# A change to a kernel

A Trainium2 kernel in raw Bass. Each change is traced through the code before it is run; then its result is given, and at the end why.

## The inputs

From the reference program:

~~~python
kernel_name = 'mk_sandwich_d2_jaxref_r8_966fe1'
~~~

The reference program's inputs, by name, type and shape:

~~~text
L0_attn_hidden_states: float32 [2, 512, 512]
L0_attn_W_in: float32 [2048, 512]
L0_attn_conv_w: float32 [1024, 4]
L0_attn_conv_b: float32 [1024]
L0_attn_W_x: float32 [64, 1024]
L0_attn_W_dt: float32 [1024, 32]
L0_attn_b_dt: float32 [1024]
L0_attn_A_log: float32 [1024, 16]
L0_attn_D: float32 [1024]
L0_attn_W_out: float32 [512, 1024]
L0_ffn_gate_qweight: int32 [64, 1376]
L0_ffn_gate_scales: float16 [4, 1376]
L0_ffn_gate_zeros: int32 [4, 172]
L0_ffn_up_qweight: int32 [64, 1376]
L0_ffn_up_scales: float16 [4, 1376]
L0_ffn_up_zeros: int32 [4, 172]
L0_ffn_down_qweight: int32 [172, 512]
L0_ffn_down_scales: float16 [11, 512]
L0_ffn_down_zeros: int32 [11, 64]
L1_attn_Wq: float32 [512, 16, 32]
L1_attn_bq: float32 [16, 32]
L1_attn_Wk: float32 [512, 16, 1]
L1_attn_bk: float32 [16, 1]
L1_attn_Wv: float32 [512, 16, 1]
L1_attn_bv: float32 [16, 1]
L1_ffn_gate_w: float32 [512, 8]
L1_ffn_up_w: float32 [512, 1024]
L1_ffn_down_w: float32 [1024, 512]
L1_ffn_fc1_w: float32 [512, 256]
L1_ffn_fc2_w: float32 [256, 512]
L1_ffn_expert_w: float32 [256, 256]
L1_ffn_ln_gamma: float32 [512]
L1_ffn_ln_beta: float32 [512]
~~~

## The kernel

This version passes the check below. Parts that the changes do not touch are left out, as marked.

~~~python
import numpy as np
import concourse.bass as bass
from concourse import mybir
from contextlib import ExitStack
F32 = mybir.dt.float32
F16 = mybir.dt.float16
F32R = mybir.dt.float32r
I32 = mybir.dt.int32
ALU = mybir.AluOpType
ACT = mybir.ActivationFunctionType
AX = mybir.AxisListType
P = 128
NB = 2
L = 512
NT = L // P
H = 512
KH = H // P
DIN = 1024
DC = DIN // P
NS = 16
R = 32
KCONV = 4
INTER = 1376
IC = -(-INTER // P)
IPAD = IC * P
DH = 16
NH = 32
# ... lines 28 to 42 stand in the diff
        if c == 0 and n in (8, 9, 12, 13):
# ... lines 44 to 65 stand in the diff
    items += [("tr", "ffn", 0, t) for t in range(NT)]
    items += [("out", 1, t) for t in range(NT)]
    for i in range(IC):
        items += [("g", 0, i), ("u", 0, i)]
        if i == IC - 1:
            items += [("tr", "ffn", 1, t) for t in range(NT)]
    for i in range(IC):
        items += [("g", 1, i), ("u", 1, i)]
        if i == 4:
            items += [("tr", "att", 0, t) for t in range(NT)]
        if i == 5:
            items += [("qkv", 0)]
        if i == 9:
            items += [("tr", "moe", 0, t) for t in range(NT)]
    for b in range(NB):
        items += [("logits", b)]
        items += [("fc1", b, m) for m in range(LAT)]
        items += [("exp", b, m) for m in range(LAT)]
        items += [("routed", b, t) for t in range(NT)]
        for i in range(MI):
            items += [("up", b, i)]
            if b == 0 and i == 2:
                items += [("tr", "att", 1, t) for t in range(NT)]
            if b == 0 and i == 3:
                items += [("qkv", 1)]
            if b == 0 and i == MI - 1:
                items += [("tr", "moe", 1, t) for t in range(NT)]
    return {item: n for n, item in enumerate(items)}
def ln_order():
    groups = [("ssm", 0), ("ssm", 1), ("out", 0), ("ffn", 0), ("out", 1), ("ffn", 1)]
    for b in range(NB):
        groups += [("ffn16", b), ("att", b), ("atto", b), ("moe", b)]
    for b in range(NB):
        groups += [("moei", b, t) for t in range(NT)] + [("moeo", b, t) for t in range(NT)]
    return {g: n for n, g in enumerate(groups)}
def build(nc, x_in, ident_in, meanmat_in, shift_in, shifts_in, w_in, conv_in, par_in, alog_in, wx_in, wdt_in,
# ... lines 102 to 107 stand in the diff
    for item in WORK:
        if item[0] == "tr":
            XN[item[1:]] = len(XN)
    NSTEP = DC * NS
    bc_dram = nc.dram_tensor("bc_scratch", [NB, 2 * NS, L], F32).ap()
    zgu_dram = nc.dram_tensor("zgu_scratch", [2 * KH, IPAD], F32).ap()
    zd_dram = nc.dram_tensor("zd_scratch", [IC, H], F32).ap()
    with ExitStack() as ctx:
        def sem(name):
            return ctx.enter_context(nc.semaphore(name))
        KB = 1024
        arena = ctx.enter_context(nc.sbuf_tensor("arena", [P, 207 * KB // 4], F32))
        base = nc.sbuf_base - 207 * KB
        def at(name, kb, shape, dt=F32):
            return nc.alloc_sbuf_tensor_at(name, [P, *shape], dt, offset=base + int(kb * KB))
        x = at("x", 0, [NB * NT, H])
# ... lines 124 to 130 stand in the diff
        rstd = at("rstd", 18.5, [NG, NT])
        top8 = at("top8", 19, [NB, NT, 8])
        rw = at("rw", 19.25, [NB, NT])
        m16 = at("m16", 19.375, [NB, NT, 2], F16)
        ve16 = at("ve16", 19.5, [NB, NT, 2], F16)
        wx = at("wx", 20, [DC, 64])
        wdt = at("wdt", 22, [DIN])
        par = at("par", 26, [3, DC])
        convw = at("convw", 26.125, [DC, KCONV])
        aneg = at("aneg", 26.25, [DC, NS])
        w_x = at("w_x", 27, [KH, DIN])
        w_g = at("w_g", 43, [KH, DIN])
        wout = at("wout", 27, [DC, H])
        bc = at("bc", 59, [2 * NS, L])
        u = at("u", 123, [DC, L])
        dtv = at("dtv", 139, [DC, L])
        g = at("g", 155, [DC, L])
        sp = at("sp", 171, [DC, L])
        ssm = at("ssm", 171, [L])
        sq = at("sq", 173, [L])
        rr = at("rr", 175, [L])
        dbu = at("dbu", 171, [2, 2, L])
        hc = at("hc", 179, [HCS, L])
        xT = at("xT", 187, [KH, L])
        xn = at("xn", 195, [2, H])
        cacc = at("cacc", 199, [2, L])
        du = at("du", 203, [2, L])
        ssmn = at("ssmn", 203, [L])
# ... lines 159 to 204 left out
        on = at("on", 154.5, [NT, DH])
# ... lines 206 to 210 left out
                           at(f"w_{name}_lo", kb, shape, F32R))
        xm_hi = [at("xm_hi0", 187, [KH, L], F32R), at("xm_hi1", 105, [KH, L], F32R)]
        xm_lo = [at("xm_lo0", 171, [KH, L], F32R), at("xm_lo1", 113, [KH, L], F32R)]
        h1 = at("h1", 27, [2, L])
        h2 = at("h2", 31, [2, L])
        h2_hi = at("h2_hi", 121, [2, L], F32R)
        h2_lo = at("h2_lo", 75, [2, L], F32R)
        lat_hi = at("lat_hi", 195, [LAT, L], F32R)
        lat_lo = at("lat_lo", 199, [LAT, L], F32R)
        eo_hi = at("eo_hi", 97, [LAT, L], F32R)
        eo_lo = at("eo_lo", 101, [LAT, L], F32R)
# ... lines 222 to 227 stand in the diff
        ld_wx = [sem(f"ld_wx{k}") for k in range(KH)]
        ld_wg = sem("ld_wg")
        ld_ssmw = sem("ld_ssmw")
        ld_wout = sem("ld_wout")
        ld_bc = [[sem(f"ld_bc{b}_{n}") for n in range(4)] for b in range(NB)]
        ld_stage = [sem(f"ld_stage{s}") for s in range(3)]
        ld_att = sem("ld_att")
        ld_moe = [sem(f"ld_moe{n}") for n in range(3)]
        bc_stored = sem("bc_stored")
        z_stored = sem("z_stored")
        x_stored = sem("x_stored")
# ... lines 239 to 245 stand in the diff
        xn_ready = sem("xn_ready")
# ... lines 247 to 254 stand in the diff
        eps_ready = sem("eps_ready")
        exp_done = sem("exp_done")
        bmul_done = sem("bmul_done")
        scan_done = sem("scan_done")
        cmul_done = sem("cmul_done")
        ysum_done = sem("ysum_done")
        y_taken = sem("y_taken")
        yg_done = sem("yg_done")
        gate_done = sem("gate_done")
        out_done = sem("out_done")
        q_done = sem("q_done")
# ... lines 266 to 281 left out
        xmhi_done = sem("xmhi_done")
        lhi_done = sem("lhi_done")
        h2_done = sem("h2_done")
        h2hi_done = sem("h2hi_done")
        h2lo_done = sem("h2lo_done")
        down_done = sem("down_done")
        yn_done = sem("yn_done")
        moe_used = sem("moe_used")
        ym_done = sem("ym_done")
        x_done = sem("x_done")
        dve_chain = sem("dve_chain")
# ... lines 293 to 306 stand in the diff
                sp_.dma_start(dst, src).then_inc(s, 16)
            load(x[:, 0:NT, :], x_in[0:L, :].rearrange("(t p) n -> p t n", p=P), ld_x[0])
            load(ident[:], ident_in, ld_const)
            load(meanmat[0:64, :], meanmat_in, ld_const)
            load(shift[:], shift_in, ld_const)
            load(convw[:], conv_in.rearrange("p (c k) -> p c k", c=DC), ld_const)
            load(par[:], par_in.rearrange("p (c k) -> p c k", c=3), ld_const)
            load(aneg[:], alog_in.rearrange("p (c k) -> p c k", c=DC), ld_const)
            for k in range(KH):
                load(w_x[:, k, :], w_in[k * P:(k + 1) * P, 0:DIN], ld_wx[k])
            load(wx[:], wx_in.rearrange("p (c k) -> p c k", c=DC), ld_ssmw)
# ... lines 318 to 324 left out
            load(w_g[:], w_in[:, DIN:2 * DIN].rearrange("(k p) n -> p k n", p=P), ld_wg)
# ... lines 326 to 329 left out
            for b in range(NB):
# ... lines 331 to 333 left out
                sp_.wait_ge(ssmn_ready, b + 1)
                sp_.dma_start(bc_dram[b], ssmn[R:R + 2 * NS, :]).then_inc(bc_stored, 16)
                sp_.wait_ge(bc_stored, 16 * (b + 1))
                if b:
                    sp_.wait_ge(cmul_done, NSTEP)
                for n in range(4):
                    for h in range(2):
                        a = h * NS + n * 4
                        load(bc[:, a:a + 4, :], bc_dram[b:b + 1, a:a + 4, :].broadcast_to([P, 4, L]), ld_bc[b][n])
# ... lines 343 to 356 left out
            sp_.wait_ge(ysum_done, NB * NSTEP)
            stage(0)
            sp_.wait_ge(yg_done, NB * DC)
# ... lines 360 to 381 left out
            load(moe_w["fc2"][0][:], fc2_in.rearrange("(k p) n -> p k n", p=P), ld_moe[0])
            sp_.wait_ge(whi_done, 2 * IC)
            sp_.wait_ge(wlo_gu, IC)
            sp_.wait_ge(wlo_d, IC)
            load(moe_w["up"][0][:], up_in.rearrange("(k p) n -> p k n", p=P), ld_moe[1])
            sp_.wait_ge(ffn_used, IC + 8)
            load(moe_w["down"][0][:], down_in.rearrange("(k p) n -> p k n", p=P), ld_moe[2])
            for n in range(NB * NT):
                sp_.wait_ge(x_done, n + 1)
                sp_.dma_start(out[n * P:(n + 1) * P, :], x[:, n, :]).then_inc(x_stored, 16)
            sp_.wait_ge(x_stored, 16 * NB * NT)
# ... lines 393 to 400 stand in the diff
                pe.wait_ge(xn_ready, XN[item[1:]] + 1)
                n = XN[item[1:]] % 2
                for k in range(KH):
                    last = pe.transpose(bank(item)[:, k * P:(k + 1) * P], src[:, n, k * P:(k + 1) * P], ident[:])
                last.then_inc(work_ready, 1)
            def product(item, parts, rows=P, cols=slice(0, L)):
                for n, (lhsT, rhs) in enumerate(parts):
                    last = pe.matmul(bank(item)[0:rows, cols], lhsT, rhs, start=(n == 0), stop=(n == len(parts) - 1))
                return last
            def halves(w_hi, w_lo, v_hi, v_lo):
                return [(w_hi, v_hi), (w_lo, v_hi), (w_hi, v_lo)]
# ... lines 412 to 416 left out
            def ssm_part(b, c):
                pe.wait_ge(u_ready, b * DC + c + 1)
                last = pe.matmul(psum[0:64, SSM_BANK, :], wx[:, c, :], u[:, c, :], start=(c == 0), stop=(c == DC - 1))
                if c == DC - 1:
                    last.then_inc(ssm_ready, 1)
            def gate_part(b, c):
                item = ("gate", b, c)
                start(item)
                product(item, [(w_g[:, k, c * P:(c + 1) * P], xT[:, k, :]) for k in range(KH)])\
                    .then_inc(work_ready, 1)
# ... lines 427 to 431 left out
            def qkv_part(b):
                pe.wait_ge(ld_att, 16 * 7)
                pe.wait_ge(wq_done, 2)
                for t in range(NT):
                    wait_taken(pe, ("tr", "att", b, t))
# ... lines 437 to 442 left out
            for t in range(NT):
                turn("ssm", 0, t, xn)
            for t in range(NT):
                wait_taken(pe, ("tr", "ssm", 0, t))
            for k in range(KH):
                pe.wait_ge(ld_wx[k], 16)
            for c in range(DC):
                x_part(0, c)
                if c == 2:
                    pe.wait_ge(ld_ssmw, 32)
                if c >= 2:
# ... lines 454 to 471 stand in the diff
                    out_part(0, 0)
                pe.wait_ge(ssmn_ready, b + 1)
                for c in range(DC):
                    item = ("dt", b, c)
                    start(item)
# ... lines 477 to 483 stand in the diff
                        out_part(0, t)
                for c in range(DC):
                    for n in range(NS):
                        k = (b * DC + c) * NS + n
                        for item in side_work(b, c, n):
                            if item[0] == "gate":
                                gate_part(*item[1:])
                            if item[0] == "tr":
                                turn(*item[1:], xn)
                            if item[0] == "x":
                                for t in range(NT):
                                    wait_taken(pe, ("tr", "ssm", 1, t))
                                x_part(*item[1:])
                            if item[0] == "ssm":
# ... lines 498 to 502 left out
                        pe.wait_ge(cmul_done, k + 1)
                        pe.matmul(psum[:, Y_BANK, :], ident[:], hc[:, k % HCS, :], start=(n == 0),
                                  stop=(n == NS - 1)).then_inc(ysum_done, 1)
            for t in range(NT):
                turn("ffn", 0, t, xnc)
            pe.wait_ge(yg_done, NB * DC)
            for t in range(NT):
                out_part(1, t)
            for b in range(NB):
                for t in range(NT):
                    wait_taken(pe, ("tr", "ffn", b, t))
                def down(i):
# ... lines 515 to 518 left out
                    if i == 0:
                        if b == 0:
                            pe.wait_ge(y_taken, NB * DC)
                        else:
                            pe.wait_ge(y16_done, NT)
                    for t in range(NT):
                        cols = slice(t * P, (t + 1) * P)
                        for n, (v, w) in enumerate(halves(it_hi[:, k % 2, cols], it_lo[:, k % 2, cols],
                                                          d_hi[:, i, :], d_lo[:, i, :])):
                            last = pe.matmul(psum[:, t, :], v, w, start=(i == 0 and n == 0),
                                             stop=(i == IC - 1 and n == 2))
                    last.then_inc(ffn_used, 1)
                for i in range(IC):
# ... lines 532 to 546 left out
                    if b == 0 and i == IC - 1:
                        for t in range(NT):
                            turn("ffn", 1, t, xnc)
# ... lines 550 to 564 left out
            for b in range(NB):
                for t in range(NT):
                    wait_taken(pe, ("tr", "moe", b, t))
# ... lines 568 to 605 left out
                def moe_down(i):
                    k = b * MI + i
                    pe.wait_ge(h2lo_done, k + 1)
                    if i == 0:
                        mw_ready(3, MI)
                        pe.wait_ge(y16_done, NB * NT)
                        if b:
                            pe.wait_ge(ym_done, NT * b)
                    for t in range(NT):
                        tok = slice(t * P, (t + 1) * P)
                        for n, (v, w) in enumerate(halves(h2_hi[:, k % 2, tok], h2_lo[:, k % 2, tok],
                                                          moe_w["down"][1][:, i, :], moe_w["down"][2][:, i, :])):
                            last = pe.matmul(psum[:, t, :], v, w, start=(i == 0 and n == 0),
# ... lines 619 to 643 left out
        def _(dve):
            n_chain = [0]
            def link(ins):
                n_chain[0] += 1
                ins.then_inc(dve_chain, 1)
                dve.wait_ge(dve_chain, n_chain[0])
            def stats(group, tiles):
# ... lines 651 to 653 left out
                link(last)
# ... lines 655 to 658 left out
            def inv_std(group, tiles):
                n = LN[group]
                dve.wait_ge(std_ready, n + 1)
                link(dve.reciprocal(rstd[:, n, 0:tiles], std[:, n, 0:tiles]))
            def mean_of(group, j):
                return mv[:, LN[group], j, 0:1]
            def rstd_of(group, j):
                return rstd[:, LN[group], j:j + 1]
            def x_tiles(b):
                return [x[:, b * NT + t, :] for t in range(NT)]
            def norm_tile(layer, b, t, dst):
                n = XN[(layer, b, t)]
                if n >= 2:
                    back = [k for k, v in XN.items() if v == n - 2][0]
                    wait_work(dve, ("tr",) + back)
                dve.tensor_scalar(dst[:, n % 2, :], x[:, b * NT + t, :], mean_of((layer, b), t),
# ... lines 675 to 686 stand in the diff
                                                    ALU.mult, ALU.add)
                    if j < KCONV - 1:
                        link(last)
                last.then_inc(taken_sem(item), 1)
            def times_c(k):
                b, n = k // NSTEP, k % NS
                dve.wait_ge(scan_done, k + 1)
                if n % 4 == 0 and k % NSTEP < NS:
# ... lines 695 to 701 stand in the diff
                dve.wait_ge(ysum_done, NS * (k + 1))
                dve.scalar_tensor_tensor(u[:, c, :], u[:, c, :], par[:, 2, c:c + 1], psum[:, Y_BANK, :],
                                         ALU.mult, ALU.add).then_inc(y_taken, 1)
            def keep_gate(c):
                item = ("gate", 0, c)
                wait_work(dve, item)
                dve.tensor_copy(g[:, c, :], bank(item)).then_inc(taken_sem(item), 1)
            def times_gate(b, c):
                k = b * DC + c
                dve.wait_ge(y_taken, k + 1)
                if b == 0:
                    dve.wait_ge(gate_done, c + 1)
                else:
                    wait_taken(dve, ("gate", b, c))
                dve.tensor_tensor(g[:, c, :], g[:, c, :], u[:, c, :], ALU.mult).then_inc(yg_done, 1)
            def take_out(b, t):
                item = ("out", b, t)
                wait_work(dve, item)
                dve.tensor_copy(obuf[b][:, t, :], bank(item)).then_inc(taken_sem(item), 1)
            def out_add(b):
                group = ("out", b)
                for t in range(NT):
                    link(dve.tensor_scalar(obuf[b][:, t, :], obuf[b][:, t, :], mean_of(group, t),
                                           rstd_of(group, t), ALU.subtract, ALU.mult))
# ... lines 726 to 732 stand in the diff
            inv_std(("ssm", 0), NT)
            for t in range(NT):
                norm_tile("ssm", 0, t, xn)
            dve.wait_ge(ld_z, 16 * 5)
            for words, rows, width, scales, raw, done in ((zr, 2 * KH, IPAD, zs, zi, zo), (zdr, IC, H, zds, zdi, zdo)):
                n = width // 8
                link(dve.tensor_tensor(raw[0:rows, :].rearrange("p (a b) -> p a b", b=8),
                                       words[0:rows, :].unsqueeze(2).broadcast_to([rows, n, 8]),
                                       shifts[0:rows, :].unsqueeze(1).broadcast_to([rows, n, 8]),
                                       ALU.logical_shift_right))
                link(dve.tensor_scalar(raw[0:rows, :], raw[0:rows, :], 15, None, ALU.bitwise_and))
                dve.scalar_tensor_tensor(done[0:rows, :], raw[0:rows, :], 1.0, scales[0:rows, :], ALU.add,
                                         ALU.mult).then_inc(z_done, 1)
            for c in range(DC):
                conv(0, c)
# ... lines 748 to 765 stand in the diff
                    item = ("dt", b, c)
                    wait_work(dve, item)
# ... lines 768 to 773 stand in the diff
                    dve.wait_ge(sp_ready, 3 * b + h + 1)
# ... lines 775 to 782 stand in the diff
                for c in range(DC):
                    for n in range(NS):
# ... lines 785 to 791 stand in the diff
                            times_c(k - 1)
                        if c and n == 1:
                            plus_d(b, c - 1)
                        if b == 0:
                            if c and n == 2:
# ... lines 797 to 802 stand in the diff
                            if c == 0 and n == 6:
                                inv_std(("ssm", 1), NT)
# ... lines 805 to 811 stand in the diff
                                    wait_taken(dve, ("out", 0, t))
                                stats(("out", 0), [obuf[0][:, t, :] for t in range(NT)])
                            if c == 1 and n == 12:
                                inv_std(("out", 0), NT)
                                out_add(0)
                            if c == 3 and n == 5:
                                stats(("ffn", 0), x_tiles(0))
                            if c == 4 and n == 10:
                                inv_std(("ffn", 0), NT)
                            if c >= 3 and c % 2 and n == 12:
                                times_gate(1, c - 3)
                                times_gate(1, c - 2)
                times_c((b + 1) * NSTEP - 1)
# ... lines 825 to 830 left out
            def unpack(i):
# ... lines 832 to 835 left out
                link(dve.tensor_scalar(q_d[s][:], q_d[s][:], shift[:, 0:1], 15, ALU.logical_shift_right,
                                       ALU.bitwise_and))
                dve.tensor_tensor(w_gu[s][:], q_gu[s][:], s_gu[s][:], ALU.mult).then_inc(q_done, 1)
                dve.tensor_tensor(w_d[s][:], q_d[s][:], s_d[s][:], ALU.mult).then_inc(q_done, 1)
# ... lines 840 to 842 left out
            def low_turned(b):
                for t in range(NT):
                    item = ("tr", "ffn", b, t)
                    cols = slice(t * P, (t + 1) * P)
                    dve.wait_ge(xhi_done, NT * b + t + 1)
                    dve.tensor_tensor(xf_lo[b][:, :, cols], bank(item).rearrange("p (k t) -> p k t", k=KH),
                                      xf_hi[b][:, :, cols], ALU.subtract).then_inc(taken_sem(item), 1)
            def low_moe(b):
                for t in range(NT):
                    item = ("tr", "moe", b, t)
                    cols = slice(t * P, (t + 1) * P)
                    dve.wait_ge(xmhi_done, NT * b + t + 1)
                    dve.tensor_tensor(xm_lo[b][:, :, cols], bank(item).rearrange("p (k t) -> p k t", k=KH),
                                      xm_hi[b][:, :, cols].bitcast(F32), ALU.subtract).then_inc(taken_sem(item), 1)
            def ffn_inner(b, i):
# ... lines 858 to 862 left out
                dve.tensor_tensor(it[:, k % 2, :], sg[:, k % 2, :], bank(("u", b, i)), ALU.mult)\
                    .then_inc(taken_sem(("u", b, i)), 1)
# ... lines 865 to 870 left out
            def ffn_stats16(b):
# ... lines 872 to 875 left out
                link(last)
                for t in range(NT):
                    last = dve.bn_aggr(mv[:, n, t, :], bst[:, t, :])
                link(last)
                link(dve.tensor_copy(m16[:, b, :, :], mv[:, n, :, :]))
                dve.tensor_scalar(ve16[:, b, :, 0], m16[:, b, :, 1], EPS16, None, ALU.add).then_inc(stats_ready, 1)
            def ffn_inv16(b):
                n = LN[("ffn16", b)]
                dve.wait_ge(std_ready, n + 1)
                link(dve.reciprocal(rstd[:, n, :], ve16[:, b, :, 1]))
            def ffn_add16(b, t):
                n = LN[("ffn16", b)]
                link(dve.tensor_scalar(d16[:], y16[:, t, :], m16[:, b, t, 0:1], None, ALU.subtract))
                link(dve.tensor_scalar(n16[:], d16[:], rstd[:, n, t:t + 1], None, ALU.mult))
                link(dve.tensor_tensor(x[:, b * NT + t, :], x[:, b * NT + t, :], n16[:], ALU.add))
            full = [P, NT, DH, DH]
            def att_scores(b):
                item = ("qkv", b)
                wait_work(dve, item)
                dve.tensor_tensor(qkv[:], bank(item)[:, 0:NT * QKV].rearrange("p (a b) -> p a b", a=NT),
                                  bqkv[:].unsqueeze(1).broadcast_to([P, NT, QKV]), ALU.add)\
                    .then_inc(taken_sem(item), 1)
# ... lines 898 to 900 left out
                link(dve.tensor_tensor(sc[:], q_b, k_b, ALU.mult))
                link(dve.tensor_reduce(smax[:], sc[:], AX.X, ALU.max))
                dve.tensor_tensor(sc[:], sc[:], smax[:].unsqueeze(3).broadcast_to(full), ALU.subtract)\
                    .then_inc(s_ready, 1)
            def att_values(b):
                v_b = qkv[:, :, 2 * DH:].unsqueeze(2).broadcast_to(full)
                dve.wait_ge(p_ready, b + 1)
                dve.tensor_reduce(den[:], pr[:], AX.X, ALU.add)
                link(dve.tensor_tensor(sc[:], pr[:], v_b, ALU.mult))
                dve.tensor_reduce(num[:], sc[:], AX.X, ALU.add)
                link(dve.reciprocal(den[:], den[:]))
                link(dve.tensor_tensor(num[:], num[:], den[:], ALU.mult))
                stats(("atto", b), [num[:, t, :] for t in range(NT)])
            def att_add(b):
                group = ("atto", b)
                inv_std(group, NT)
                for t in range(NT):
                    last = dve.tensor_scalar(on[:, t, :], num[:, t, :], mean_of(group, t), rstd_of(group, t),
                                             ALU.subtract, ALU.mult)
                link(last)
                for t in range(NT):
                    x3 = x[:, b * NT + t, :].rearrange("p (d h) -> p d h", d=DH)
                    last = dve.tensor_tensor(x3, x3, on[:, t, :].unsqueeze(2).broadcast_to([P, DH, NH]), ALU.add)
                link(last)
            def between(b, i):
# ... lines 926 to 949 left out
            for t in range(NT):
                norm_tile("ffn", 0, t, xnc)
# ... lines 952 to 956 left out
            for i in range(IC):
# ... lines 958 to 965 left out
                if i == 2:
                    stats(("ffn", 1), x_tiles(1))
# ... lines 968 to 971 left out
                if i == 3:
                    inv_std(("ffn", 1), NT)
                if i == 7:
                    dve.wait_ge(ld_att, 16 * 7)
                    dve.tensor_reduce(wqkv[:, :, 0:DH], wqraw[:], AX.X, ALU.add).then_inc(wq_done, 1)
                    dve.tensor_reduce(bqkv[:, 0:DH], bqraw[:], AX.X, ALU.add).then_inc(wq_done, 1)
                if i == IC - 3:
                    norm_tile("ffn", 1, 0, xnc)
                    norm_tile("ffn", 1, 1, xnc)
            norm_tile("ffn", 1, 2, xnc)
            norm_tile("ffn", 1, 3, xnc)
            low_turned(1)
            for i in range(IC):
                ffn_inner(1, i)
                between(0, i)
# ... lines 987 to 994 left out
            def route(b):
                item = ("logits", b)
                wait_work(dve, item)
                for t in range(NT):
                    last = dve.max(top8[:, b, t, :], bank(item)[:, t * NE:(t + 1) * NE])
                last.then_inc(taken_sem(item), 1)
                wait_taken(dve, item)
                dve.tensor_tensor(rw[:, b, :], top8[:, b, :, 0], top8[:, b, :, 1], ALU.add).then_inc(rw_ready, 1)
            def low_latent(b, name, hi, lo):
                for m in range(LAT):
                    item = (name, b, m)
                    dve.wait_ge(lhi_done, 2 * LAT * b + LAT * (name == "exp") + m + 1)
                    dve.tensor_tensor(lo[:, m, :], bank(item), hi[:, m, :].bitcast(F32), ALU.subtract)\
                        .then_inc(taken_sem(item), 1)
# ... lines 1009 to 1013 left out
            def moe_sum(b):
                for t in range(NT):
# ... lines 1016 to 1018 left out
                    dve.tensor_tensor(y, psum[:, t, :], y, ALU.add).then_inc(ym_done, 1)
                    dve.wait_ge(ym_done, NT * b + t + 1)
                    stats(("moei", b, t), [y])
            def moe_affine(b):
                for t in range(NT):
# ... lines 1024 to 1026 left out
                    link(dve.scalar_tensor_tensor(y, y, mean_of(group, 0), gam[:], ALU.subtract, ALU.mult))
                    link(dve.scalar_tensor_tensor(y, y, rstd_of(group, 0), bet[:], ALU.mult, ALU.add))
                    stats(("moeo", b, t), [y])
            def moe_norm(b):
                for t in range(NT):
# ... lines 1032 to 1034 left out
                    dve.tensor_scalar(y, y, mean_of(group, 0), rstd_of(group, 0), ALU.subtract, ALU.mult)\
                        .then_inc(yn_done, 1)
            route(0)
            between(1, 0)
            low_latent(0, "fc1", lat_hi, lat_lo)
            low_latent(0, "exp", eo_hi, eo_lo)
            between(1, 1)
            between(1, 2)
            for i in range(MI):
                h2_low(0, i)
                if i in (0, 1):
                    between(1, i + 3)
                if i in (3, 4, 5):
                    between(1, i + 2)
# ... lines 1049 to 1069 left out
        def _(act):
            def root(group, tiles):
                n = LN[group]
                act.wait_ge(stats_ready, n + 1)
                act.activation(std[:, n, 0:tiles], mv[:, n, 0:tiles, 1], ACT.Sqrt, bias=epst[:, 0:1])\
                    .then_inc(std_ready, 1)
            def root16(b):
                act.wait_ge(stats_ready, LN[("ffn16", b)] + 1)
                act.activation(ve16[:, b, :, 1], ve16[:, b, :, 0], ACT.Sqrt).then_inc(std_ready, 1)
            def take_turned(layer, b, t, dst):
                item = ("tr", layer, b, t)
                wait_work(act, item)
                act.copy(dst[:, :, t * P:(t + 1) * P], bank(item).rearrange("p (k t) -> p k t", k=KH))\
                    .then_inc(taken_sem(item), 1)
            def silu_gate(b, c):
                item = ("gate", b, c)
                if b == 0:
                    wait_taken(act, item)
                    act.activation(g[:, c, :], g[:, c, :], ACT.Silu).then_inc(gate_done, 1)
                else:
                    wait_work(act, item)
# ... lines 1091 to 1096 stand in the diff
                    act.wait_ge(yg_done, c + 1)
                act.activation(u[:, c, :], cacc[:, c % 2, :], ACT.Silu).then_inc(u_ready, 1)
            def take_out(b, t):
# ... lines 1100 to 1117 stand in the diff
                    act.wait_ge(act_chain, 1)
                    act.mul(aneg[:], aneg[:], -1.0).then_inc(a_ready, 1)
                n0 = 1 + b * (DC + 1)
                act.wait_ge(ssmn_ready, b + 1)
                for c in range(DC):
                    wait_taken(act, ("dt", b, c))
                    act.activation(sp[:, c, :], dtv[:, c, :], ACT.Abs).then_inc(act_chain, 1)
                act.wait_ge(act_chain, n0 + DC)
                act.activation(sp[:], sp[:], ACT.Exp, scale=-1.0).then_inc(act_chain, 1)
                act.wait_ge(act_chain, n0 + DC + 1)
                for part in SP_PARTS:
                    act.activation(sp[:, part, :], sp[:, part, :], ACT.Ln, bias=1.0).then_inc(sp_ready, 1)
                act.wait_ge(a_ready, 1)
                for c in range(DC):
                    act.wait_ge(dt_ready, 3 * b + (c > 1) + (c > 3) + 1)
                    for n in range(NS):
# ... lines 1134 to 1146 stand in the diff
                                take_turned("ssm", 1, n - 10, xT)
                            if c == 0 and n in (14, 15):
                                take_turned("ssm", 1, n - 12, xT)
                        else:
                            if c == 1 and n == 8:
                                root(("out", 0), NT)
                            if c == 3 and n == 8:
                                root(("ffn", 0), NT)
                            if c % 2 and n == 12:
                                silu_gate(1, c - 1)
                                silu_gate(1, c)
# ... lines 1158 to 1163 left out
            def high_turned(b):
                for t in range(NT):
                    item = ("tr", "ffn", b, t)
                    wait_work(act, item)
                    act.copy(xf_hi[b][:, :, t * P:(t + 1) * P], bank(item).rearrange("p (k t) -> p k t", k=KH))\
                        .then_inc(xhi_done, 1)
            def high_moe(b):
                for t in range(NT):
                    item = ("tr", "moe", b, t)
                    wait_work(act, item)
                    act.copy(xm_hi[b][:, :, t * P:(t + 1) * P], bank(item).rearrange("p (k t) -> p k t", k=KH))\
# ... lines 1175 to 1184 left out
            def ffn_silu(k):
                b, i = divmod(k, IC)
# ... lines 1187 to 1190 left out
                act.activation(sg[:, k % 2, :], bank(item), ACT.Silu).then_inc(taken_sem(item), 1)
            def ffn_high(k):
                b, i = divmod(k, IC)
# ... lines 1194 to 1197 left out
            def take16(b):
                act.wait_ge(ffn_used, IC * (b + 1))
                for t in range(NT):
                    act.copy(y16[:, t, :], psum[:, t, :]).then_inc(y16_done, 1)
            def att_exp(b):
                act.wait_ge(s_ready, b + 1)
                act.activation(pr[:], sc[:], ACT.Exp, scale=float(DH) ** -0.5).then_inc(p_ready, 1)
# ... lines 1205 to 1211 left out
            for k in range(NB * IC):
                b, i = divmod(k, IC)
# ... lines 1214 to 1223 left out
                if k == 2:
                    root(("ffn", 1), NT)
# ... lines 1226 to 1250 left out
            def relu(b, i):
# ... lines 1252 to 1256 left out
                act.activation(h1[:, k % 2, :], bank(item), ACT.Relu).then_inc(taken_sem(item), 1)
            def h2_high(b, i):
# ... lines 1259 to 1262 left out
                elif b:
                    act.wait_ge(down_done, NT * b)
                act.copy(h2_hi[:, k % 2, :], h2[:, k % 2, :]).then_inc(h2hi_done, 1)
            def high_latent(b, name, hi):
                for m in range(LAT):
                    item = (name, b, m)
                    wait_work(act, item)
                    act.copy(hi[:, m, :], bank(item)).then_inc(lhi_done, 1)
            for b in range(NB):
# ... lines 1272 to 1281 left out
                for t in range(NT):
                    item = ("routed", b, t)
                    wait_work(act, item)
                    act.activation(rt[b][:, t, :], bank(item), ACT.Identity, scale=rw[:, b, t:t + 1])\
                        .then_inc(taken_sem(item), 1)
                for i in range(MI):
# ... lines 1288 to 1300 left out
                            root(("moe", 1), NT)
                        if i == 7:
                            high_moe(1)
                    elif i == 0:
                        for t in range(NT):
                            root(("moeo", 0, t), 1)
            for name in ("moei", "moeo"):
                for t in range(NT):
                    root((name, 1, t), 1)
        @block.gpsimd
        def _(pool):
            n_chain = 0
            for b in range(NB):
                for c in range(DC):
                    pool.wait_ge(dt_ready, 3 * b + (3 if c >= 4 else 2))
                    if c == 0:
                        pool.wait_ge(bc_stored, 16 * (b + 1))
                    pool.tensor_tensor(du[:, c % 2, :], dtv[:, c, :], u[:, c, :], ALU.mult).then_inc(pool_chain, 1)
                    n_chain += 1
                    pool.wait_ge(pool_chain, n_chain)
                    for p in range(NS // 2):
                        k = (b * DC + c) * NS // 2 + p
                        if k >= 2:
                            pool.wait_ge(scan_done, 2 * (k - 1))
                        if c == 0 and p % 2 == 0:
                            pool.wait_ge(ld_bc[b][p // 2], 32)
                        pool.tensor_tensor(dbu[:, k % 2, :, :],
                                           du[:, c % 2, :].unsqueeze(1).broadcast_to([P, 2, L]),
                                           bc[:, 2 * p:2 * p + 2, :], ALU.mult).then_inc(bmul_done, 1)
# ... lines 1330 to 1341 left out
            def add_out(b):
                for t in range(NT):
                    k = b * NT + t
                    pool.wait_ge(yn_done, k + 1)
                    pool.tensor_tensor(x[:, k, :], x[:, k, :], rt[b][:, t, :], ALU.add).then_inc(x_done, 1)
# ... lines 1347 to 1354 left out
            for b in range(NB):
                for i in range(MI):
# ... lines 1357 to 1360 left out
                    pool.tensor_tensor(h2[:, k % 2, :], h1[:, k % 2, :], h1[:, k % 2, :], ALU.mult)\
# ... lines 1362 to 1365 left out
def kernel(**inputs):
# ... lines 1367 to 1380 left out
    for a, e in ((0, R), (R, R + NS), (R + NS, R + 2 * NS)):
# ... lines 1382 to 1390 left out
    arrays = {
        "x_in": arr("L0_attn_hidden_states").reshape(NB * L, H),
# ... lines 1393 to 1428 left out
    args["out"] = nc.dram_tensor("out", [NB * L, H], F32, kind="ExternalOutput").ap()
    build(nc, **args)
    r = _run(nc, [arrays], core_ids=[0])
    return r.results[0]["out"].reshape(NB, L, H)
~~~

## The check

Each version is built for the chip and then run in the instruction-level simulator with its race detector on. The run must end, and the outputs must be finite and agree with the reference within bounds. A version can fail by a data race, a semaphore race, a deadlock, NaN or inf, wrong values, a read of memory that it has not written, or a refusal by the build. The simulator fills memory that was never written with NaN and refuses most reads of bytes that still belong to an earlier tile.

## Change 1, to the kernel above

~~~diff
--- before.py
+++ after.py
@@ -28,15 +28,14 @@
 QKV = 3 * DH
 MI = 1024 // P
 LAT = 256 // P
-RING = 3
 NE = 8
-SLOTS = 3
+SLOTS = 4
 HCS = 4
 EPS = 1e-5
 EPS16 = float(np.float16(1e-5))
 EPS_RMS = 1e-6
-X_AT = [(0, 15)] + [(c, 5) for c in range(1, DC)]
-CONV_AT = [(1, 3)] + [(c, 8) for c in range(1, DC)]
+X_AT = [(0, 15)] + [(c, 4) for c in range(1, DC)]
+CONV_AT = [(1, 4)] + [(c, 8) for c in range(1, DC)]
 SP_PARTS = [slice(0, 2), slice(2, 4), slice(4, DC)]
 def side_work(b, c, n):
     if b == 0:
@@ -44,22 +43,22 @@
             return [("tr", "ssm", 1, (8, 9, 12, 13).index(n))]
         return [("x", 1, k) for k in range(DC) if (c, n) == X_AT[k]] + \
             [("ssm", 1, k) for k in range(DC - 1) if (c, n) == (k + 1, 12)]
-    if n == 4:
+    if c == 0 and n == 3:
+        return [("out", 0, NT - 1)]
+    if n == (4 if c % 2 else 10):
         return [("gate", 1, c)]
-    if c == 0 and n == 9:
-        return [("out", 0, NT - 1)]
     return []
 def pe_order():
     items = [("tr", "ssm", 0, t) for t in range(NT)] + [("x", 0, c) for c in range(DC)]
     for b in range(NB):
         if b == 0:
             between = [("gate", 0, c) for c in range(DC)]
-            items += between[:1] + [("ms", b)] + between[1:3]
+            items += between[:1] + [("ms", b)] + between[1:2]
         else:
             between = [("out", 0, t) for t in range(NT)]
             items += [("ms", b)] + between[:1]
         items += [("dt", b, c) for c in range(DC)]
-        items += between[3:] if b == 0 else between[1:NT - 1]
+        items += between[2:] if b == 0 else between[1:NT - 1]
         for c in range(DC):
             for n in range(NS):
                 items += [item for item in side_work(b, c, n) if item[0] != "ssm"]
@@ -102,6 +101,7 @@
           wout_in, qgu_in, qd_in, sgu_in, zgu_in, sd_in, zd_in, wq_in, wkv_in, bq_in, bkv_in, gate_in, up_in,
           down_in, fc1_in, fc2_in, exp_in, gamma_in, beta_in, out):
     WORK = pe_order()
+    FIRST3 = WORK[("tr", "ffn", 0, 0)]
     LN = ln_order()
     NG = len(LN)
     XN = {}
@@ -124,7 +124,7 @@
         ident = at("ident", 16, [P])
         meanmat = at("meanmat", 16.5, [64])
         shift = at("shift", 16.75, [1], I32)
-        epst = at("epst", 16.78125, [1])
+        epst = at("epst", 16.78125, [2])
         bst = at("bst", 16.8125, [NT, 6])
         mv = at("mv", 17, [NG, NT, 2])
         std = at("std", 18, [NG, NT])
@@ -222,6 +222,7 @@
         rt = [at("rt0", 35, [NT, H]), at("rt1", 171, [NT, H])]
         psum = ctx.enter_context(nc.psum_tensor("psum", [P, 8, L], F32))
         Y_BANK, SSM_BANK = 3, 4
+        SLOT = (0, 1, 2, 5)
         ld_x = [sem(f"ld_x{b}") for b in range(NB)]
         ld_const = sem("ld_const")
         ld_z = sem("ld_z")
@@ -239,7 +240,8 @@
         z_done = sem("z_done")
         a_ready = sem("a_ready")
         work_ready = sem("work_ready")
-        taken = [sem(f"taken{j}") for j in range(RING)]
+        taken2 = [sem(f"taken2_{j}") for j in range(2)]
+        taken3 = [sem(f"taken3_{j}") for j in range(3)]
         ssm_ready = sem("ssm_ready")
         stats_ready = sem("stats_ready")
         std_ready = sem("std_ready")
@@ -247,8 +249,6 @@
         conv_ready = sem("conv_ready")
         u_ready = sem("u_ready")
         sq_ready = sem("sq_ready")
-        ms_ready = sem("ms_ready")
-        rms_ready = sem("rms_ready")
         ssmn_ready = sem("ssmn_ready")
         sp_ready = sem("sp_ready")
         dt_ready = sem("dt_ready")
@@ -293,14 +293,18 @@
         pool_chain = sem("pool_chain")
         act_chain = sem("act_chain")
         block = ctx.enter_context(nc.Block())
+        def ring(item):
+            n = WORK[item]
+            return divmod(n, 2)[::-1] if n < FIRST3 else divmod(n - FIRST3, 3)[::-1]
         def bank(item):
-            return psum[:, 8 - RING + WORK[item] % RING, :]
+            j = ring(item)[0]
+            return psum[:, (6 if WORK[item] < FIRST3 else 5) + j, :]
         def taken_sem(item):
-            return taken[WORK[item] % RING]
+            return (taken2 if WORK[item] < FIRST3 else taken3)[ring(item)[0]]
         def wait_work(eng, item):
             eng.wait_ge(work_ready, WORK[item] + 1)
         def wait_taken(eng, item):
-            eng.wait_ge(taken_sem(item), WORK[item] // RING + 1)
+            eng.wait_ge(taken_sem(item), ring(item)[1] + 1)
         @block.sync
         def _(sp_):
             def load(dst, src, s):
@@ -393,8 +397,14 @@
         @block.tensor
         def _(pe):
             def start(item):
-                if WORK[item] >= RING:
-                    pe.wait_ge(taken_sem(item), WORK[item] // RING)
+                used = ring(item)[1]
+                if used:
+                    pe.wait_ge(taken_sem(item), used)
+                elif WORK[item] == FIRST3:
+                    pe.wait_ge(cmul_done, NB * NSTEP)
+                    for name, n in WORK.items():
+                        if FIRST3 - 2 <= n < FIRST3:
+                            wait_taken(pe, name)
             def turn(layer, b, t, src):
                 item = ("tr", layer, b, t)
                 start(item)
@@ -454,18 +464,16 @@
                     ssm_part(0, c - 2)
             for b in range(NB):
                 if b == 0:
+                    pe.wait_ge(ld_wg, 16)
+                    gate_part(0, 0)
                     ssm_part(b, DC - 2)
                 ssm_part(b, DC - 1)
-                if b == 0:
-                    pe.wait_ge(ld_wg, 16)
-                    gate_part(0, 0)
                 start(("ms", b))
                 pe.wait_ge(sq_ready, b + 1)
                 pe.matmul(bank(("ms", b))[0:64, :], meanmat[0:64, :], sq[0:64, :], start=True, stop=True)\
                     .then_inc(work_ready, 1)
                 if b == 0:
                     gate_part(0, 1)
-                    gate_part(0, 2)
                 else:
                     pe.wait_ge(ld_wout, 16)
                     pe.wait_ge(yg_done, DC)
@@ -477,7 +485,7 @@
                     pe.matmul(bank(item), wdt[0:R, c * P:(c + 1) * P], ssmn[0:R, :], start=True, stop=True)\
                         .then_inc(work_ready, 1)
                 if b == 0:
-                    for c in range(3, DC):
+                    for c in range(2, DC):
                         gate_part(0, c)
                 else:
                     for t in range(1, NT - 1):
@@ -675,12 +683,8 @@
                                   rstd_of((layer, b), t), ALU.subtract, ALU.mult).then_inc(xn_ready, 1)
             def conv(b, c):
                 item = ("x", b, c)
-                wait_work(dve, item)
-                if b * DC + c >= 2:
-                    dve.wait_ge(u_ready, b * DC + c - 1)
+                dve.wait_ge(conv_ready, b * DC + c + 1)
                 a, src = cacc[:, c % 2, :], bank(item)
-                link(dve.tensor_scalar(a, src, convw[:, c, KCONV - 1:KCONV], par[:, 0, c:c + 1],
-                                       ALU.mult, ALU.add))
                 for j in range(1, KCONV):
                     last = dve.scalar_tensor_tensor(a[:, j:], src[:, 0:L - j],
                                                     convw[:, c, KCONV - 1 - j:KCONV - j], a[:, j:],
@@ -695,7 +699,7 @@
                     dve.wait_ge(ld_bc[b][n // 4], 32)
                 if k >= HCS:
                     dve.wait_ge(ysum_done, k - HCS + 1)
-                dve.tensor_tensor(hc[:, k % HCS, :], psum[:, k % SLOTS, :], bc[:, NS + n, :], ALU.mult)\
+                dve.tensor_tensor(hc[:, k % HCS, :], psum[:, SLOT[k % SLOTS], :], bc[:, NS + n, :], ALU.mult)\
                     .then_inc(cmul_done, 1)
             def plus_d(b, c):
                 k = b * DC + c
@@ -726,7 +730,8 @@
                     dve.tensor_tensor(x[:, b * NT + t, :], x[:, b * NT + t, :], obuf[b][:, t, :], ALU.add)\
                         .then_inc(out_done, 1)
                 dve.wait_ge(out_done, NT * (b + 1))
-            dve.memset(epst[:], EPS).then_inc(eps_ready, 1)
+            dve.memset(epst[:, 0:1], EPS).then_inc(eps_ready, 1)
+            dve.memset(epst[:, 1:2], EPS_RMS).then_inc(eps_ready, 1)
             dve.wait_ge(ld_x[0], 16)
             dve.wait_ge(ld_const, 16 * 6)
             stats(("ssm", 0), x_tiles(0))
@@ -748,18 +753,7 @@
             for b in range(NB):
                 if b == 0:
                     keep_gate(0)
-                item = ("ms", b)
-                wait_work(dve, item)
-                dve.tensor_scalar(rr[0:64, :], bank(item)[0:64, :], EPS_RMS, None, ALU.add)\
-                    .then_inc(taken_sem(item), 1)
-                wait_taken(dve, item)
-                dve.reciprocal(rr[0:64, :], rr[0:64, :]).then_inc(ms_ready, 1)
-                if b == 0:
                     keep_gate(1)
-                dve.wait_ge(rms_ready, b + 1)
-                dve.tensor_tensor(ssmn[0:64, :], ssm[0:64, :], rr[0:64, :], ALU.mult).then_inc(ssmn_ready, 1)
-                if b == 0:
-                    keep_gate(2)
                 else:
                     take_out(0, 0)
                 for c in range(DC):
@@ -768,6 +762,7 @@
                     dve.tensor_scalar(dtv[:, c, :], bank(item), par[:, 1, c:c + 1], None, ALU.add)\
                         .then_inc(taken_sem(item), 1)
                 if b == 0:
+                    keep_gate(2)
                     keep_gate(3)
                     keep_gate(4)
                 for h, part in enumerate(SP_PARTS):
@@ -775,8 +770,8 @@
                     dve.scalar_tensor_tensor(dtv[:, part, :], dtv[:, part, :], 0.0, sp[:, part, :],
                                              ALU.max, ALU.add).then_inc(dt_ready, 1)
                 if b == 0:
-                    for c in range(5, DC):
-                        keep_gate(c)
+                    keep_gate(5)
+                    keep_gate(6)
                 else:
                     take_out(0, 1)
                     take_out(0, 2)
@@ -785,7 +780,7 @@
                         k = (b * DC + c) * NS + n
                         dve.wait_ge(exp_done, k + 1)
                         dve.wait_ge(bmul_done, k // 2 + 1)
-                        dve.tensor_tensor_scan(psum[:, k % SLOTS, :], psum[:, k % SLOTS, :],
+                        dve.tensor_tensor_scan(psum[:, SLOT[k % SLOTS], :], psum[:, SLOT[k % SLOTS], :],
                                                dbu[:, k // 2 % 2, k % 2, :], 0.0, ALU.mult, ALU.add)\
                             .then_inc(scan_done, 1)
                         if c or n:
@@ -797,6 +792,8 @@
                                 times_gate(0, c - 1)
                             if (c, n) in CONV_AT:
                                 conv(1, CONV_AT.index((c, n)))
+                            if c == 0 and n == 3:
+                                keep_gate(DC - 1)
                             if c == 0 and n == 1:
                                 dve.wait_ge(ld_x[1], 16)
                                 stats(("ssm", 1), x_tiles(1))
@@ -805,7 +802,7 @@
                             if c == 0 and n in (6, 7, 10, 11):
                                 norm_tile("ssm", 1, (6, 7, 10, 11).index(n), xn)
                         else:
-                            if c == 0 and n == 14:
+                            if c == 0 and n == 11:
                                 take_out(0, NT - 1)
                             if c == 1 and n == 5:
                                 for t in range(NT):
@@ -1091,6 +1088,13 @@
                     for t in range(NT):
                         wait_taken(act, ("out", 0, t))
                     act.activation(g[:, c, :], bank(item), ACT.Silu).then_inc(taken_sem(item), 1)
+            def conv_tap(b, c):
+                item = ("x", b, c)
+                wait_work(act, item)
+                if b * DC + c >= 2:
+                    act.wait_ge(u_ready, b * DC + c - 1)
+                act.activation(cacc[:, c % 2, :], bank(item), ACT.Identity, bias=par[:, 0, c:c + 1],
+                               scale=convw[:, c, KCONV - 1:KCONV]).then_inc(conv_ready, 1)
             def conv_silu(b, c):
                 wait_taken(act, ("x", b, c))
                 if b:
@@ -1100,18 +1104,23 @@
                 item = ("out", b, t)
                 wait_work(act, item)
                 act.copy(obuf[b][:, t, :], bank(item)).then_inc(taken_sem(item), 1)
-            act.wait_ge(eps_ready, 1)
+            act.wait_ge(eps_ready, 2)
             root(("ssm", 0), NT)
             for t in range(NT):
                 take_turned("ssm", 0, t, xT)
+            conv_tap(0, 0)
             for c in range(DC):
+                if c + 1 < DC:
+                    conv_tap(0, c + 1)
                 conv_silu(0, c)
             for b in range(NB):
                 act.wait_ge(ssm_ready, b + 1)
                 act.copy(ssm[0:64, :], psum[0:64, SSM_BANK, :])
                 act.activation(sq[0:64, :], psum[0:64, SSM_BANK, :], ACT.Square).then_inc(sq_ready, 1)
-                act.wait_ge(ms_ready, b + 1)
-                act.activation(rr[0:64, :], rr[0:64, :], ACT.Sqrt).then_inc(rms_ready, 1)
+                item = ("ms", b)
+                wait_work(act, item)
+                act.activation(rr[0:64, :], bank(item)[0:64, :], ACT.Sqrt, bias=epst[0:64, 1:2])\
+                    .then_inc(taken_sem(item), 1)
                 if b == 0:
                     act.wait_ge(ld_const, 16 * 6)
                     act.activation(aneg[:], aneg[:], ACT.Exp).then_inc(act_chain, 1)
@@ -1134,13 +1143,16 @@
                         k = (b * DC + c) * NS + n
                         if k >= SLOTS:
                             act.wait_ge(cmul_done, k - SLOTS + 1)
-                        act.activation(psum[:, k % SLOTS, :], dtv[:, c, :], ACT.Exp,
+                        act.activation(psum[:, SLOT[k % SLOTS], :], dtv[:, c, :], ACT.Exp,
                                        scale=aneg[:, c, n:n + 1]).then_inc(exp_done, 1)
                         if b == 0:
                             if c == 0 and n == 4:
                                 root(("ssm", 1), NT)
+                            if (c, n) == (1, 3):
+                                conv_tap(1, 0)
                             if n == 8:
                                 if c:
+                                    conv_tap(1, c)
                                     conv_silu(1, c - 1)
                                 silu_gate(0, c)
                             if c == 0 and n in (10, 11):
@@ -1311,6 +1323,8 @@
         def _(pool):
             n_chain = 0
             for b in range(NB):
+                wait_taken(pool, ("ms", b))
+                pool.tensor_tensor(ssmn[0:64, :], ssm[0:64, :], rr[0:64, :], ALU.divide).then_inc(ssmn_ready, 1)
                 for c in range(DC):
                     pool.wait_ge(dt_ready, 3 * b + (3 if c >= 4 else 2))
                     if c == 0:
~~~

### Trace

1. Hunks in order.
- Constants: `RING` goes, `SLOTS` 3→4, `X_AT` to (c,4), `CONV_AT[0]` to (1,4).
- `side_work`: out(0,3) at (0,3); gate(1,c) at n=4 for odd c, n=10 for even c.
- `pe_order`: two gates rather than three sit ahead of the dt items.
- `FIRST3`; `epst` widened to two words; `SLOT=(0,1,2,5)`.
- Semaphores: `taken2`, `taken3` in; `taken`, `ms_ready`, `rms_ready` out.
- `ring`, `bank`, `taken_sem`, `wait_taken`, `start`: two banks (6,7) before `FIRST3`, three (5,6,7) after.
- PE: gate(0,0) before ssm(0,6); gates 2..7 after dt.
- DVE: the conv's first tap and the ms work leave; keep_gates and take_out(0,3) move.
- ACT: `conv_tap`, and Sqrt straight from the ms bank with an eps bias.
- Pool: `ssmn = ssm / rr`.

2. Item numbers. tr ssm0 0–3, x0 4–11, gate00 12, ms0 13, gate01 14, dt0 15–22, gate02..07 23–28, tr ssm1 29–32, x(1,0..7) 33–40, ms1 41, out00 42, dt1 43–50, out01 51, out02 52, out03 53, gate(1,0..7) 54–61, FIRST3 = 62. The printed PE code issues in that order: `gate_part(0, 0)`, ms, `gate_part(0, 1)`, dt, `range(2, DC)`, then side work. `work_ready` counts therefore match.

3. Ring counts. Item n<62 waits for `taken2[n%2] >= n//2`, the taking of n-2. Increments on one semaphore come from different engines, but item n cannot be produced before n-2 is taken, so they are ordered. No count can be met by a wrong increment.

4. Does the two-bank ring stall at the start? ACT runs tap0, tap1, silu0, tap2, silu1. x(0,2) needs x(0,0) taken by conv(0,0), which needs `conv_ready` 1 from tap0. ssm(0,0) needs `u_ready` 1, silu0, whose tap1 needs x(0,1), already issued. tap(c) waits `u_ready >= c-1`, silu(c-2), so `cacc[c%2]` is free. gate00 needs x(0,6) taken; ms0 needs x(0,7). gate01 needs gate00 taken by `keep_gate(0)`. dt0 needs ms0 taken by ACT's Sqrt; dt1 needs gate01 taken by `keep_gate(1)`, which DVE runs before its dt loop. That chain moves.

5. After dt: gate02 needs dt6, gate03 dt7, gate04 gate02, and `keep_gate(2)` to `(4)` follow the dt loop. gate05 and gate06 need gates 3 and 4. gate07 needs gate05, kept after the softplus parts. `keep_gate(7)` runs at (0,3). PE's tr ssm1 at n=8 (29) needs gate06, and at n=9 (30) needs gate07 taken. Both are ahead.

6. Middle of b=0. tr2 at PE n=12 needs tr0 taken, by ACT at n=10; tr3 at 13 needs tr1, by ACT at 11. x(1,0) at n=15 waits for all four; ACT takes the last after exp 15, whose own wait is `cmul_done` 12. DVE reaches that without PE going past k=15, since times_c(11) needs only `ysum_done` 8. ACT at (1,3) waits for x(1,0), PE k=15. DVE's conv(1,0) at (1,4) follows scan 20, which itself follows the tap.

7. For c≥1: x(1,c) at PE (c,4), tap at ACT (c,8), conv at DVE (c,8). Is there a cycle at (c,8)? DVE waits for the tap, ACT waits for `work_ready` of x(1,c), and PE at (c,4) needs only earlier cmuls and x(1,c-2) or tr3 taken. tap(1,2) waits `u_ready` 9, silu(1,0), done at ACT (1,8). silu(1,c-1) needs conv(1,c-1), already run. ssm(1,k) at (k+1,12) follows silu(1,k) at (k+1,8). No cycle.

8. b=1. dt1 of the batch (44) needs out00 (42) taken; DVE's `take_out(0, 0)` precedes dt. out03 at (0,3) needs out01, taken before the scans. gate(1,0) at (0,10) needs out02. gate(1,1) at (1,4) needs out03, taken by DVE at (0,11). gate(1,2) at (2,10) needs gate(1,0), taken by ACT at (1,12); the same offset repeats to gate(1,6) at (6,10) after ACT (5,12), and gate(1,7) needs gate(1,5), also taken there. `silu_gate` at odd c finds both gates issued.

9. Bank 5. Before 62 only the scans use it: exp k waits `cmul_done >= k-3`, the multiply of k-4 on the same slot. Scan waits `exp_done` and `times_c` waits `scan_done`. Item 62 is the first ring use of bank 5, and `start` waits `cmul_done, NB * NSTEP` and both of 60 and 61 taken. Items 63 and 64 have `used` 0 and no wait of their own in `start`, but they follow on PE, and a queue that has stalled on those waits cannot issue them sooner. The Trainium skill's PSUM page requires a guard by bank against engine collisions; these waits give it. Later items need n-3, as before.

10. Sqrt's operands. `epst[0:64, 1:2]` is written by the second memset and ACT waits `eps_ready, 2`, both increments. Bytes: 16.78125 KiB + 8 ends before `bst` at +32. `par` and `convw` in conv_tap: ACT has passed `stats_ready`, which DVE gives after `ld_const` 96. The Trainium skill's ScalarE page allows per-partition scale and bias operands, and PSUM input is legal.

11. Pool's divide. Both inputs and the output are SBUF at partition 0, so the ban on GpSimd touching PSUM is kept. `rr` is ACT's, and `wait_taken(pool, ("ms", b))` waits its increment; `ssm` was written earlier by ACT, a strict FIFO queue. ACT overwrites ssm and rr through `sp` only after `ssmn_ready`. Whether `ALU.divide` is accepted on that engine the Trainium skill does not say; nothing printed rules it out. The arithmetic is ssm / sqrt(ms + eps), the old formula.

12. Does Pool's `ssmn` for b=1 overrun `du` slot 0 at 203? Its last reader is c=6, pairs 48–55. Pair 63 waited `scan_done` 124, hence those products finished. Then du for c=0 overwrites ssmn: `dt_ready` follows every dt taken, and `bc_stored` covers the DMA. The b=1 ssm write into dbu's bytes follows `ssm_ready` 2, PE having waited for all b=0 cmuls. Clear.

13. xT: ACT's first copy of tr ssm1 waits `work_ready` 30, behind gate07, so its readers are done. silu_gate(1,0)'s write of `g` still waits for all out(0,t) taken.

14. `conv_ready` was declared already; no printed line other than `conv_tap` increments it. Unprinted lines could name `RING` or `taken`, and cannot be judged.

15. Weighing: no ordering gap, cycle or wrong value was found. The riskiest new access is bank 5 shared by scan and ring, closed by `pe.wait_ge(cmul_done, NB * NSTEP)`; the remaining doubt is the Pool divide. The forecast is a pass.

Verdict before the run: it passes the check (chance of passing: 86 in 100).

### Result

The version was refused by the build.

~~~text
AssertionError: tensor_tensor on nc.gpsimd: divide with in0 dt.float32, in1 dt.float32 and out dt.float32 has no Pool-engine datapath: with a floating-point out the Pool engine runs only pow, or add, subtract and mult on floating-point inputs (neuron-cc: NCC_IBIR766 "the Pool engine only supports pow/add/subtract/mult for float TensorTensor", or NCC_IXCG966 / NCC_IXCG083 when in0 is a 32- or 64-bit integer); use nc.vector.tensor_tensor
  line 1444, in kernel: build(nc, **args)
  line 1322, in build: @block.gpsimd
  line 1327, in _: pool.tensor_tensor(ssmn[0:64, :], ssm[0:64, :], rr[0:64, :], ALU.divide).then_inc(ssmn_ready, 1)
~~~

## Trying a fix

The build refuses Pool's `tensor_tensor` with `ALU.divide`: `in0`, `in1` and `out` are all float32, and for a floating-point output that engine runs only pow, add, subtract and mult. The line is `pool.tensor_tensor(ssmn[0:64, :], ssm[0:64, :], rr[0:64, :], ALU.divide)`, which change 1 added in place of DVE's reciprocal and multiply. Step 11 left the opcode open and did not settle it. No other printed line divides on Pool. A repair has to form `ssm / rr` on an engine that has the operation and still raise `ssmn_ready` once per batch. The message names `nc.vector.tensor_tensor`. The divide can stand before `take_out(0, 0)`, where the old multiply stood; `out_part(0, 0)` waits for `ld_wout`, whose load is in left-out lines. ACT's direct Sqrt stays.

~~~diff
--- before.py
+++ after.py
@@ -754,4 +754,7 @@
                 if b == 0:
                     keep_gate(0)
+                wait_taken(dve, ("ms", b))
+                dve.tensor_tensor(ssmn[0:64, :], ssm[0:64, :], rr[0:64, :], ALU.divide).then_inc(ssmn_ready, 1)
+                if b == 0:
                     keep_gate(1)
                 else:
@@ -1324,6 +1327,4 @@
             n_chain = 0
             for b in range(NB):
-                wait_taken(pool, ("ms", b))
-                pool.tensor_tensor(ssmn[0:64, :], ssm[0:64, :], rr[0:64, :], ALU.divide).then_inc(ssmn_ready, 1)
                 for c in range(DC):
                     pool.wait_ge(dt_ready, 3 * b + (3 if c >= 4 else 2))
~~~

The divide moves to the engine the message names, so this refusal goes. `wait_taken(dve, ("ms", b))` covers ACT's Sqrt and its earlier copy into `ssm`, and `ssmn_ready` still counts one per batch. The wait needs neither `keep_gate(1)` nor `take_out(0, 0)`, so no cycle arises. The `ssmn` write again follows DVE's own scans and waits, as in the passing kernel. What remains is a second fault in the two-bank ring or in left-out lines that the build had not reached. Chance of passing: 85 in 100.

The patched version was refused by the build.

~~~text
DOES NOT COMPILE: (TensorTensor: I-3151)Source Kernel "kernel:"File "kernel.py",line 757 [INTERNAL_ERROR] [NCC_IXCG966] Instruction engine check failed (DVE)
 6# 0x000055C02744F59B in bin/walrus_driver
[cut]
~~~

### A second try, on top of the first

The run shows that the first try's patch fell short. Pool's refusal is gone, but the divide is refused on DVE as well: the back end reports `NCC_IXCG966`, "Instruction engine check failed (DVE)", for a `TensorTensor` at line 757, and the printout is cut after the stack. By the line numbers of the failing version that is the moved `tensor_tensor` with `ALU.divide`; the other `tensor_tensor` calls in the printed DVE code take operations the passing kernel already used. So a float32 tensor-by-tensor divide has no place on either engine. The repair has to form the quotient from accepted operations: `dve.reciprocal` on `rr`, then a multiply by `ssm`, as the passing kernel did. `link` must stand between them, since the multiply reads `rr` just written by the same engine.

~~~diff
--- before.py
+++ after.py
@@ -755,5 +755,6 @@
                     keep_gate(0)
                 wait_taken(dve, ("ms", b))
-                dve.tensor_tensor(ssmn[0:64, :], ssm[0:64, :], rr[0:64, :], ALU.divide).then_inc(ssmn_ready, 1)
+                link(dve.reciprocal(rr[0:64, :], rr[0:64, :]))
+                dve.tensor_tensor(ssmn[0:64, :], ssm[0:64, :], rr[0:64, :], ALU.mult).then_inc(ssmn_ready, 1)
                 if b == 0:
                     keep_gate(1)
~~~

Both operations stood on DVE in the passing kernel, over the same buffers and rows, so the engine check should accept them. `link` raises and awaits `dve_chain`, which keeps its own count, and ACT writes `rr` for the next batch only after scans that follow the multiply. The value is `ssm` times 1 over sqrt(ms + eps), with the reciprocal now after the root. The simulator has still run nothing of the new rings, so a hidden race or a stall in left-out lines is the remaining risk. Chance of passing: 86 in 100.

The patched version passed the check.

The last run confirms that the build accepts the reciprocal and multiply on DVE and that the kernel passes; it was not run on a chip. The patch cures the fault for the check. It gives up Pool's share of the normalisation. A Pool multiply behind a DVE reciprocal, with a semaphore between, is another place, untested. Whether the quotient must stand before `take_out(0, 0)` leans on left-out lines, and no run tested it.

## Why change 1 failed

The operation and its engine decide the case, while the program is being built; order, semaphores and values play no part. `ssm`, `rr` and `ssmn` are declared through `at(...)` with its default `dt=F32`, and Pool's float list, which comes from the build's message, has no divide. The second refusal adds the DVE rule: the back end does not take this tensor-by-tensor divide there either, although the first message pointed to that engine.

Before the change these lines were safe because the quotient was never a divide: `dve.reciprocal` and `ALU.mult` formed it on DVE, with ACT's Sqrt between them.

On a chip. The build refuses this version, so no program exists and nothing reaches a chip.

The trace in hindsight. Step 11 went wrong. It looked at the right instruction, said "nothing printed rules it out", and went on as if the operation were legal. Silence was treated as permission.

The printed code gave grounds for more doubt. The old lines formed this quotient with a reciprocal and a multiply on DVE. The Pool `tensor_tensor` calls printed in the kernel use `ALU.mult` or `ALU.add`, so divide was a new operation among them, and no printed DVE `tensor_tensor` divided either. Step 15 named the divide as the remaining doubt, yet ranked bank 5 as the riskiest access and forecast a pass.

Step 12 guards against `ssmn` overrunning `du` for a write issued from Pool; in the patched version that write comes from DVE, after DVE's own scans.

To carry over. When a change moves float arithmetic from DVE to GpSimd, check the ALU operation against what Pool's float `tensor_tensor` supports: pow, add, subtract and mult, not divide. The build refused the float32 tensor-by-tensor divide on DVE as well, so form such a quotient with a reciprocal and a multiply. An operation that no passing instruction of an engine uses is an open risk until a rule or a run allows it, even where an error message suggests it.
